# Rework of the routed feed-forward stage to produce the hidden layer already transposed, with per-tile expert weights staged by the Vector engine, plus a shorter mask lead and reordered gate logs

A Trainium2 kernel in raw Bass, reviewed for correctness before it was run.

## The reference

~~~python
import numpy as np
import jax
import jax.numpy as jnp
def _softmax(x, axis=-1):
    return jax.nn.softmax(x, axis=axis)
def _gelu(x):
    return jax.nn.gelu(x, approximate=True)
def _silu(x):
    return jax.nn.silu(x)
def _sigmoid(x):
    return jax.nn.sigmoid(x)
def _layernorm(x, axis=-1, eps=1e-05):
    m = jnp.mean(x, axis=axis, keepdims=True)
    v = jnp.var(x, axis=axis, keepdims=True)
    return (x - m) / jnp.sqrt(v + eps)
def _scatter_add(tgt, idx, src, axis=0):
    return tgt.at[idx].add(src)
def _segment_sum(src, seg, n):
    return jax.ops.segment_sum(src, seg, n)
kernel_name = 'mk_audio_tower_d1_tok_aud1d512_r4_1fe26c'
def setup_inputs(seed: int=0):
    np.random.seed(seed)
    _w = jnp.asarray
    def _rec_inputs():
        import jax
        import jax.numpy as jnp
        _rk = jax.random.key(seed)
        x = -0.00238186 + 1.00146 * jax.random.normal(jax.random.fold_in(_rk, 1), (64, 5000), jnp.float32)
        return x
    x = _rec_inputs()
    def _L0_tok_setup():
        import jax, jax.numpy as jnp
        import numpy as np
        B, E, G, P = (8, 16, 5000, 128)
        MASK_DENSITY = 0.1
        key = jax.random.key(seed)
        k_x, k_w, k_m = jax.random.split(key, 3)
        x = jax.random.normal(k_x, (B, G), dtype=jnp.float32)
        weight = jax.random.normal(k_w, (E, G, P), dtype=jnp.float32) * 0.01
        bias = jnp.zeros((E, P), dtype=jnp.float32)
        mask = (jax.random.uniform(k_m, (G, P)) < MASK_DENSITY).astype(jnp.float32)
        return {'x': x, 'weight': weight, 'bias': bias, 'mask': mask}
    _L0_tok_all = _L0_tok_setup()
    _L0_tok_in = {k: v for k, v in _L0_tok_all.items() if k in ('weight', 'bias', 'mask')}
    del _L0_tok_all
    def _L0_attn_setup():
        import jax, jax.numpy as jnp
        import numpy as np
        DIM = 128
        HEADS = 8
        DIM_HEAD = 64
        DIM_INNER = HEADS * DIM_HEAD
        FRAC_GRAD = 0.5
        SCALE = DIM_HEAD ** (-0.5)
        EPS_CUMPROD = 1e-10
        EPS_INV = 1e-08
        def _rms_norm(x, gamma):
            nrm = jnp.linalg.norm(x, axis=-1, keepdims=True)
            return x / jnp.maximum(nrm, 1e-12) * DIM ** 0.5 * gamma
        def _safe_cumprod(t, axis):
            t = jnp.clip(t, EPS_CUMPROD, 1.0)
            return jnp.exp(jnp.cumsum(jnp.log(t), axis=axis))
        key = jax.random.key(seed)
        ks = jax.random.split(key, 8)
        b, n = (2, 512)
        x = jax.random.normal(ks[0], (b, n, DIM), dtype=jnp.float32)
        gamma = jnp.ones((DIM,), dtype=jnp.float32)
        w_qkv = jax.random.normal(ks[1], (DIM, 3 * DIM_INNER), dtype=jnp.float32) * 0.02
        b_qkv = jnp.zeros((3 * DIM_INNER,), dtype=jnp.float32)
        w_a = jax.random.normal(ks[2], (DIM, DIM_INNER), dtype=jnp.float32) * 0.02
        b_a = jnp.full((DIM_INNER,), 2.0, dtype=jnp.float32)
        w_out = jax.random.normal(ks[3], (DIM_INNER, DIM), dtype=jnp.float32) * 0.02
        b_out = jnp.zeros((DIM,), dtype=jnp.float32)
        return {'x': x, 'gamma': gamma, 'w_qkv': w_qkv, 'b_qkv': b_qkv, 'w_a': w_a, 'b_a': b_a, 'w_out': w_out, 'b_out': b_out}
    _L0_attn_all = _L0_attn_setup()
    _L0_attn_in = {k: v for k, v in _L0_attn_all.items() if k in ('gamma', 'w_qkv', 'b_qkv', 'w_a', 'b_a', 'w_out', 'b_out')}
    del _L0_attn_all
    def _L0_ffn_setup():
        import jax, jax.numpy as jnp
        import numpy as np
        B, S, D, F, E = (4, 512, 128, 512, 8)
        key = jax.random.key(seed)
        k = jax.random.split(key, 5)
        x = jax.random.normal(k[0], (B, S, D), dtype=jnp.float32)
        Ws = jax.random.normal(k[1], (D, E), dtype=jnp.float32) * 0.02
        bs = jnp.zeros((E,), dtype=jnp.float32)
        W1 = jax.random.normal(k[2], (E, D, F), dtype=jnp.float32) * 0.02
        b1 = jnp.zeros((E, F), dtype=jnp.float32)
        W2 = jax.random.normal(k[3], (E, F, D), dtype=jnp.float32) * 0.02
        b2 = jnp.zeros((E, D), dtype=jnp.float32)
        return {'x': x, 'Ws': Ws, 'bs': bs, 'W1': W1, 'b1': b1, 'W2': W2, 'b2': b2}
    _L0_ffn_all = _L0_ffn_setup()
    _L0_ffn_in = {k: v for k, v in _L0_ffn_all.items() if k in ('Ws', 'bs', 'W1', 'b1', 'W2', 'b2')}
    del _L0_ffn_all
    return {'x': x, 'L0_tok_weight': _L0_tok_in['weight'], 'L0_tok_bias': _L0_tok_in['bias'], 'L0_tok_mask': _L0_tok_in['mask'], 'L0_attn_gamma': _L0_attn_in['gamma'], 'L0_attn_w_qkv': _L0_attn_in['w_qkv'], 'L0_attn_b_qkv': _L0_attn_in['b_qkv'], 'L0_attn_w_a': _L0_attn_in['w_a'], 'L0_attn_b_a': _L0_attn_in['b_a'], 'L0_attn_w_out': _L0_attn_in['w_out'], 'L0_attn_b_out': _L0_attn_in['b_out'], 'L0_ffn_Ws': _L0_ffn_in['Ws'], 'L0_ffn_bs': _L0_ffn_in['bs'], 'L0_ffn_W1': _L0_ffn_in['W1'], 'L0_ffn_b1': _L0_ffn_in['b1'], 'L0_ffn_W2': _L0_ffn_in['W2'], 'L0_ffn_b2': _L0_ffn_in['b2']}
def reference(x, L0_tok_weight, L0_tok_bias, L0_tok_mask, L0_attn_gamma, L0_attn_w_qkv, L0_attn_b_qkv, L0_attn_w_a, L0_attn_b_a, L0_attn_w_out, L0_attn_b_out, L0_ffn_Ws, L0_ffn_bs, L0_ffn_W1, L0_ffn_b1, L0_ffn_W2, L0_ffn_b2):
    import jax
    import jax.numpy as jnp
    def _L0_tok_ref(x, weight, bias, mask):
        import jax, jax.numpy as jnp
        import numpy as np
        B, E, G, P = (8, 16, 5000, 128)
        MASK_DENSITY = 0.1
        W = weight * mask[None, :, :]
        out = jnp.einsum('bg,egp->bep', x, W)
        return out + bias[None, :, :]
    def _L0_attn_ref(x, gamma, w_qkv, b_qkv, w_a, b_a, w_out, b_out):
        import jax, jax.numpy as jnp
        import numpy as np
        DIM = 128
        HEADS = 8
        DIM_HEAD = 64
        DIM_INNER = HEADS * DIM_HEAD
        FRAC_GRAD = 0.5
        SCALE = DIM_HEAD ** (-0.5)
        EPS_CUMPROD = 1e-10
        EPS_INV = 1e-08
        def _rms_norm(x, gamma):
            nrm = jnp.linalg.norm(x, axis=-1, keepdims=True)
            return x / jnp.maximum(nrm, 1e-12) * DIM ** 0.5 * gamma
        def _safe_cumprod(t, axis):
            t = jnp.clip(t, EPS_CUMPROD, 1.0)
            return jnp.exp(jnp.cumsum(jnp.log(t), axis=axis))
        b, n, _ = x.shape
        x = _rms_norm(x, gamma)
        qkv = x @ w_qkv + b_qkv
        qkv = qkv.reshape(b, n, 3, HEADS, DIM_HEAD).transpose(2, 0, 3, 1, 4)
        q, k, v = (qkv[0], qkv[1], qkv[2])
        q = q * SCALE
        a = (x @ w_a + b_a).reshape(b, n, HEADS, DIM_HEAD).transpose(0, 2, 1, 3)
        a = a * FRAC_GRAD + jax.lax.stop_gradient(a) * (1.0 - FRAC_GRAD)
        a = jax.nn.sigmoid(a)
        a_cum = _safe_cumprod(a, axis=-2)
        a_cum_inv = 1.0 / jnp.maximum(a_cum, EPS_INV)
        q = q * a_cum
        k = k * a_cum_inv
        sim = jnp.einsum('bhid,bhjd->bhij', q, k)
        causal_mask = jnp.triu(jnp.ones((n, n), dtype=bool), k=1)
        attn = jnp.where(causal_mask, 0.0, sim)
        out = jnp.einsum('bhij,bhjd->bhid', attn, v)
        out = out.transpose(0, 2, 1, 3).reshape(b, n, DIM_INNER)
        return out @ w_out + b_out
    def _L0_ffn_ref(x, Ws, bs, W1, b1, W2, b2):
        import jax, jax.numpy as jnp
        import numpy as np
        B, S, D, F, E = (4, 512, 128, 512, 8)
        Bb, Ss, Dd = x.shape
        xt = x.reshape(-1, Dd)
        logits = xt @ Ws + bs
        probs = jax.nn.softmax(logits, axis=-1)
        prob_max = jnp.max(probs, axis=-1)
        routes = jnp.argmax(probs, axis=-1)
        onehot = jax.nn.one_hot(routes, W1.shape[0], dtype=xt.dtype)
        def expert_ffn(w1, bb1, w2, bb2):
            h = jax.nn.gelu(xt @ w1 + bb1, approximate=False)
            return h @ w2 + bb2
        y = jax.vmap(expert_ffn)(W1, b1, W2, b2)
        out = jnp.einsum('te,etd->td', onehot, y)
        out = out * prob_max[:, None]
        return out.reshape(Bb, Ss, Dd)
    h = _L0_tok_ref(x, L0_tok_weight, L0_tok_bias, L0_tok_mask)
    h = h + _L0_attn_ref(_layernorm(h, axis=-1), L0_attn_gamma, L0_attn_w_qkv, L0_attn_b_qkv, L0_attn_w_a, L0_attn_b_a, L0_attn_w_out, L0_attn_b_out)
    h = h + _L0_ffn_ref(_layernorm(h, axis=-1), L0_ffn_Ws, L0_ffn_bs, L0_ffn_W1, L0_ffn_b1, L0_ffn_W2, L0_ffn_b2)
    return h
_drawn_inputs = setup_inputs
def setup_inputs(seed=0):
    import zlib
    import numpy as np
    out = dict(_drawn_inputs(seed))
    spreads = {'L0_tok_bias': (0.0, 0.1),
     'L0_attn_gamma': (1.0, 0.6),
     'L0_attn_b_qkv': (0.0, 0.1),
     'L0_attn_b_a': (2.0, 0.6),
     'L0_attn_b_out': (0.0, 0.1),
     'L0_ffn_bs': (0.0, 0.1),
     'L0_ffn_b1': (0.0, 0.51),
     'L0_ffn_b2': (0.0, 0.1)}
    factors = {'L0_attn_w_a': 8.0}
    for name, (base, spread) in spreads.items():
        noise = np.random.default_rng([zlib.crc32(name.encode()), seed]).standard_normal(out[name].shape)
        drawn = base * np.exp(spread * noise) if base else spread * noise
        out[name] = jnp.asarray(drawn.astype(out[name].dtype))
    for name, factor in factors.items():
        out[name] = (out[name] * factor).astype(out[name].dtype)
    return out
~~~

## The kernel before

This version passed the check below.

Parts that the change does not touch are left out, as marked.

~~~python
from contextlib import ExitStack
import concourse.bass as bass
from concourse import mybir
F32 = mybir.dt.float32
BF16 = mybir.dt.bfloat16
I32 = mybir.dt.int32
ALU = mybir.AluOpType
ACT = mybir.ActivationFunctionType
AX = mybir.AxisListType
P = 128
B = 64
E = 16
G = 5000
D = 128
HEADS = 8
DH = 64
INNER = HEADS * DH
HP = HEADS // 2
NX = 8
F = 512
FC = F // P
LN_EPS = 1e-5
NORM_FLOOR = 1e-12
SCALE = DH ** -0.5
A_FLOOR = 1e-10
INV_FLOOR = 1e-8
EH = E // 2
GT = G // P
GREM = G - GT * P
TC = 2
NCH = -(-(GT + 1) // TC)
SLOT = EH * TC * D
NSLOT = 5
UB = 16
NU = B // UB
NT = 2 * NU
NTOK = B * E
HTOK = NTOK // 2
TILES = NTOK // P + NX - 1
ROW = D + 4
NCONST = 14
NO_TOKEN = 4096.0
AHEAD = {"norm": 2, "gates": 3, "values": 2, "first": 2, "pair0": 2, "pair1": 2, "pair2": 2, "pair3": 1,
         "project": 2}
LEAD = 2
B1 = slice(0, F)
B2 = slice(F, F + D)
BV = slice(F + D, F + D + INNER)
BO = slice(F + D + INNER, F + D + INNER + D)
NBIAS = F + D + INNER + D
def build(nc, x_t, weight, tok_bias, mask, gamma, w_qkv, bq, bk, b_v, w_a, ba, w_out, b_out,
          w_s, b_s, w1, b1, w2, b2, out):
    ctx = ExitStack()
    with ctx:
        def sb(name, shape, dt=F32):
            return ctx.enter_context(nc.sbuf_tensor(name, shape, dt))
        def sem(name):
            return ctx.enter_context(nc.semaphore(name))
        xT = sb("xT", [P, GT + 1, B])
        maskt = sb("maskt", [P, GT + 1, D])
        ring = sb("ring", [P, NSLOT, SLOT])
        flat = ring[:, :, :].rearrange("p a b -> p (a b)")
        w1_sb = flat[:, 0:NX * F]
        w2_sb = flat[:, NX * F:2 * NX * F]
        wqkv_sb = sb("wqkv_sb", [P, 3 * INNER])
        wa_sb = sb("wa_sb", [P, INNER])
# ... lines 67 to 74 left out
        bs_bc = sb("bs_bc", [P, NX])
        ident = sb("ident", [P, P])
        mean_w = sb("mean_w", [P, P])
        sel0 = sb("sel0", [3 * NX, P], BF16)
# ... lines 79 to 86 left out
        before = sb("before", [P, NX, NX])
        tile_no = sb("tile_no", [P, TILES])
        pidx = sb("pidx", [P, 1], I32)
        pidx8 = sb("pidx8", [P, 1], I32)
# ... lines 91 to 102 left out
        xnT = sb("xnT", [P, HTOK])
        gl = sb("gl", [P, HP, HTOK])
        cum = sb("cum", [P, HP, HTOK])
        ginv = sb("ginv", [P, HP, HTOK])
        kraw = sb("kraw", [P, 2, HTOK])
        qraw = sb("qraw", [P, 2, HTOK])
        ks = sb("ks", [P, 2, HP, HTOK])
        qs = sb("qs", [P, 2, HTOK])
        vv = sb("vv", [P, 2, NU, INNER])
        att = sb("att", [P, 4, 2, HTOK])
# ... lines 113 to 126 left out
        ntile = sb("ntile", [P, NX])
        first = sb("first", [P, NX])
        last = sb("last", [P, NX])
        slot_f = sb("slot_f", [P, NT])
        slot_i = sb("slot_i", [P, NT], I32)
        owner_c = sb("owner_c", [P, TILES, NX])
        owner_f = sb("owner_f", [P, TILES])
        owner_i = sb("owner_i", [P, TILES], I32)
        bias_f = aoT[0:3 * NX, :, :].rearrange("p a b -> p (a b)")[:, 0:NBIAS]
        bias_r = att[0:3 * NX, 0:2, :, :].rearrange("p a b c -> p (a b c)")[:, 0:NBIAS]
        bias_p = [b[0:3 * NX, 0:2, :].rearrange("p a b -> p (a b)").bitcast(BF16)[:, 0:NBIAS] for b in (gl, cum, ginv)]
        bias_b = sb("bias_b", [3 * NX, NBIAS], BF16)
        pick = sb("pick", [3 * NX, TILES, P], BF16)
        srow = ks[:, :, :, :].rearrange("p a b c -> p (a b c)")[:, 0:TILES * ROW].rearrange("p (t r) -> p t r", r=ROW)
        sx = gl[:, 0, :].rearrange("p (a b) -> p a b", a=4)
        sxT = gl[:, 1, :].rearrange("p (a b) -> p a b", a=4)
        hid = cum[:, 0:2, :]
        hidT = cum[:, 2:4, :]
        fin = ginv[:, 0, :].rearrange("p (a b) -> p a b", a=4)
        fin0 = ginv[:, 1, :].rearrange("p (a b) -> p a b", a=4)
        dest_f = sb("dest_f", [P, TILES])
        dest = sb("dest", [P, TILES], I32)
        bank = [ctx.enter_context(nc.psum_tensor(f"bank{i}", [P, 512], F32)) for i in range(8)]
        h_rows = nc.dram_tensor("h_rows", [2, B, EH * D], F32, kind="Internal").ap()
        sorted_rows = nc.dram_tensor("sorted_rows", [TILES * P, ROW], F32, kind="Internal").ap()
        slot_in = [sem(f"slot_in{i}") for i in range(NSLOT)]
        x_in = sem("x_in")
        tokb_in = sem("tokb_in")
        small_in = sem("small_in")
        bias_in = sem("bias_in")
        bias_done = sem("bias_done")
        wa_in = sem("wa_in")
        wv_in = sem("wv_in")
        wqk_in = sem("wqk_in")
        wout_in = sem("wout_in")
        w1_in = sem("w1_in")
        w2_in = sem("w2_in")
        h_out = sem("h_out")
        res_in = sem("res_in")
# ... lines 166 to 207 left out
        colmean_ps = sem("colmean_ps")
        wc_done = sem("wc_done")
        lg_ps = sem("lg_ps")
        lm_done = sem("lm_done")
        ex_done = sem("ex_done")
        oh_done = sem("oh_done")
        rank_ps = sem("rank_ps")
        rank_done = sem("rank_done")
        cnt_ps = sem("cnt_ps")
        slot_done = sem("slot_done")
        owner_done = sem("owner_done")
        pick_done = sem("pick_done")
        sx_done = sem("sx_done")
        sxT_ps = sem("sxT_ps")
        sxT_done = sem("sxT_done")
        hid_ps = sem("hid_ps")
        hid_done = sem("hid_done")
        hidT_ps = sem("hidT_ps")
        hidT_done = sem("hidT_done")
        ffn_ps = sem("ffn_ps")
        fin0_done = sem("fin0_done")
        fin_done = sem("fin_done")
        dest_done = sem("dest_done")
        block = ctx.enter_context(nc.Block())
        def rows_of(c):
            ts = (GT - 1, GT) if c == 0 else range(TC * (c - 1), TC * c)
            return [(t, P if t < GT else GREM) for t in ts]
        def slot_in_count(n):
            total = 0
            for m in range(n % NSLOT, n + 1, NSLOT):
                h, c = divmod(m, NCH)
                dmas = 2 if c == 0 else 1
                total += 16 * dmas * (2 if h == 0 else 1)
            return total
        def masked_count(n):
            return sum(3 if m % NCH == 0 else 2 for m in range(n + 1))
        def chunk_view(n):
            return ring[:, n % NSLOT, :].rearrange("p (e t d) -> p e t d", e=EH, t=TC)
# ... lines 246 to 251 left out
        class Ahead:
            def __init__(self):
                self.next = NCH
            def after(self, stage, half):
                n0 = self.next
                if half == 0:
                    count = AHEAD[stage] if stage != "route" else 2 * NCH - n0
                    self.next = min(2 * NCH, n0 + count)
                return range(n0, self.next)
        def sim_group(half, hp, key_half):
# ... lines 262 to 265 left out
        def _(sp):
            def load_chunk(n):
                half, c = divmod(n, NCH)
                s = slot_in[n % NSLOT]
                if n >= NSLOT:
                    sp.wait_ge(used, n - NSLOT + 1)
                ts = [t for t, k in rows_of(c) if k == P]
                t0, t1 = ts[0], ts[-1] + 1
                v = chunk_view(n)
                if half == 0:
                    sp.dma_start(maskt[:, t0:t1, :], m_main[:, t0:t1, :]).then_inc(s, 16)
                sp.dma_start(v[:, :, 0:t1 - t0, :], w_main[:, half * EH:(half + 1) * EH, t0:t1, :]).then_inc(s, 16)
                if c == 0:
                    if half == 0:
                        sp.dma_start(maskt[0:GREM, GT, :], m_rest).then_inc(s, 16)
                    sp.dma_start(v[0:GREM, :, 1, :], w_rest[:, half * EH:(half + 1) * EH, :]).then_inc(s, 16)
            for n in range(2 * NCH):
                load_chunk(n)
                if n == 0:
                    sp.dma_start(xT[0:GREM, GT, :], x_rest).then_inc(x_in, 16)
                    sp.dma_start(xT[:, 0:GT, :], x_main).then_inc(x_in, 16)
                if n == NCH - 1:
                    sp.dma_start(wa_sb[:], w_a).then_inc(wa_in, 16)
                    sp.dma_start(wqkv_sb[:, 2 * INNER:3 * INNER], w_qkv[:, 2 * INNER:3 * INNER]).then_inc(wv_in, 16)
                if n == NCH:
                    sp.dma_start(wqkv_sb[:, 0:2 * INNER], w_qkv[:, 0:2 * INNER]).then_inc(wqk_in, 16)
                    sp.dma_start(wout_sb[:], w_out.rearrange("(c p) d -> p c d", p=P)).then_inc(wout_in, 16)
                if n == NCH + 8:
                    sp.wait_ge(const_pool, NCONST)
                    sp.dma_start(sorted_rows.rearrange("(t p) r -> p t r", p=P),
                                 zero_row[:].rearrange("p (a r) -> p a r", a=1).broadcast_to([P, TILES, ROW]))\
                        .then_inc(zeroed, 16)
            sp.wait_ge(used, 2 * NCH)
            sp.dma_start(w1_sb.rearrange("p (e f) -> p e f", e=NX), w1.rearrange("e d f -> d e f")).then_inc(w1_in, 16)
            sp.dma_start(w2_sb.rearrange("p (e c d) -> p e c d", e=NX, c=FC),
                         w2.rearrange("e (c p) d -> p e c d", p=P)).then_inc(w2_in, 16)
            sp.wait_ge(spread, 16 * NT)
            sp.wait_ge(ao_ps, 2 * HP)
            for j in range(TILES):
                if j >= 4:
                    sp.wait_ge(srow_in[j % 4], 16 * (j // 4))
                sp.dma_start(srow[:, j, :], sorted_rows[j * P:(j + 1) * P, :]).then_inc(srow_in[j % 4], 16)
        @block.gpsimd
        def _(pool):
            count = [0]
            def link(ins):
                count[0] += 1
                ins.then_inc(pool_step, 1)
                pool.wait_ge(pool_step, count[0])
            link(nc.gpsimd.memset(ident[:], 0.0))
            nc.gpsimd.affine_select(out=ident[:], in_=ident[:], compare_op=ALU.not_equal, fill=1.0, base=0,
                                    pattern=[[-1, P]], channel_multiplier=1).then_inc(const_pool, 1)
            nc.gpsimd.memset(ones_bf[:], 1.0).then_inc(const_pool, 1)
# ... lines 319 to 332 left out
            nc.gpsimd.memset(restart[:].rearrange("p (b e) -> p b e", e=EH)[:, :, 0:1], 0.0).then_inc(const_pool, 1)
            small = dict(allow_small_or_imprecise_dtypes=True)
            nc.gpsimd.iota(rev[:], [[-1, NX]], base=NX, channel_multiplier=0, **small).then_inc(const_pool, 1)
            nc.gpsimd.iota(steps[:], [[P, NX]], base=0, channel_multiplier=0, **small).then_inc(const_pool, 1)
            nc.gpsimd.iota(tile_no[:], [[1, TILES]], base=0, channel_multiplier=0, **small).then_inc(const_pool, 1)
            nc.gpsimd.iota(pidx[:], [[0, 1]], base=0, channel_multiplier=1).then_inc(const_pool, 1)
            link(nc.gpsimd.memset(before[:], 1.0))
# ... lines 340 to 362 left out
            for t in range(NT):
                pool.indirect_dma_start(out=sorted_rows, out_offset=bass.IndirectOffsetOnAxis(ap=slot_i[:, t:t + 1], axis=0),
                                        in_=rows[:, t, :], in_offset=None).then_inc(spread, 16)
            pool.wait_ge(dest_done, 1)
            out_rows = out.rearrange("b e d -> (b e) d")
            for j in range(TILES):
                pool.wait_ge(fin_done, j + 1)
                pool.indirect_dma_start(out=out_rows, out_offset=bass.IndirectOffsetOnAxis(ap=dest[:, j:j + 1], axis=0),
                                        in_=fin[:, j % 4, :], in_offset=None,
                                        bounds_check=NTOK - 1, oob_is_err=False).then_inc(stored[j % 4], 16)
            for k in range(4):
                pool.wait_ge(stored[k], 16 * len(range(k, TILES, 4)))
        @block.scalar
        def _(act):
# ... lines 377 to 384 left out
            for i in range(3):
                act.dma_start(bias_f[i * NX:(i + 1) * NX, B1], b1).then_inc(bias_in, 16)
                act.dma_start(bias_f[i * NX:(i + 1) * NX, B2], b2).then_inc(bias_in, 16)
            act.dma_start(bias_f[:, BV], b_v.broadcast_to([3 * NX, INNER])).then_inc(bias_in, 16)
# ... lines 389 to 392 left out
            for half in range(2):
# ... lines 394 to 399 left out
                def gate(g):
                    act.wait_ge(gate_cum, 2 * half + g + 1)
                    nc.scalar.activation(gl[:, 2 * g:2 * g + 2, :], cum[:, 2 * g:2 * g + 2, :], ACT.Exp, scale=-1.0)\
                        .then_inc(gate_a, 1)
                    act.wait_ge(gate_cap, 2 * half + g + 1)
                    nc.scalar.activation(ginv[:, 2 * g:2 * g + 2, :], ginv[:, 2 * g:2 * g + 2, :], ACT.Exp)\
                        .then_inc(gate_inv, 1)
                def gate_log(g):
                    act.wait_ge(gate_clip, 2 * half + g + 1)
                    nc.scalar.activation(gl[:, 2 * g:2 * g + 2, :], gl[:, 2 * g:2 * g + 2, :], ACT.Ln)\
                        .then_inc(gate_ln, 1)
                def values(u):
# ... lines 412 to 416 left out
                    if i >= 2:
                        act.wait_ge(k_done, i - 1)
                    nc.scalar.activation(kraw[:, i % 2, :], bank[2][:], ACT.Identity, bias=bk_sb[:, hp:hp + 1])\
                        .then_inc(k_raw, 1)
                    act.wait_ge(q_ps, i + 1)
                    if i >= 2:
                        act.wait_ge(q_done, i - 1)
                    nc.scalar.activation(qraw[:, i % 2, :], bank[3][:], ACT.Identity, bias=bq_sb[:, hp:hp + 1])\
                        .then_inc(q_raw, 1)
                for hp in range(HP):
                    act.wait_ge(gate_ps, half * HP + hp + 1)
                    if half and hp == 0:
                        act.wait_ge(q_done, HP)
                    if half == 0 and hp == 0:
                        act.wait_ge(bias_done, 1)
                    nc.scalar.activation(gl[:, hp, :], bank[4 + hp][:], ACT.Exp, scale=-1.0,
                                         bias=nba_sb[:, hp:hp + 1]).then_inc(gate_exp, 1)
                values(0)
                values(1)
                gate_log(0)
                gate_log(1)
                values(2)
                values(3)
                key_query(0)
                gate(0)
                key_query(1)
                gate(1)
                for hp in range(HP):
                    if hp + 2 < HP:
                        key_query(hp + 2)
                    i = half * HP + hp
                    act.wait_ge(ao_ps, i + 1)
                    if half and hp == 0:
                        act.wait_ge(y_ps, half)
                    nc.scalar.activation(aoT[:, hp, :], bank[1][:], ACT.Copy).then_inc(ao_done, 1)
                act.wait_ge(h1T_ps, half + 1)
                nc.scalar.activation(h1T[:], bank[1][:], ACT.Copy).then_inc(h1T_done, 1)
                act.wait_ge(lm_done, half + 1)
                nc.scalar.activation(ex[:], lg[:], ACT.Exp).then_inc(ex_done, 1)
            def take_xT(j):
                act.wait_ge(sxT_ps, j + 1)
                if j >= 4:
                    act.wait_ge(hid_ps, j - 3)
                nc.scalar.activation(sxT[:, j % 4, :], bank[j % 2][:, 0:P], ACT.Copy).then_inc(sxT_done, 1)
            take_xT(0)
            take_xT(1)
            for j in range(TILES):
                act.wait_ge(hid_ps, j + 1)
                if j >= 2:
                    act.wait_ge(hidT_ps, j - 1)
                nc.scalar.activation(hid[:, j % 2, :], bank[2 + j % 2][:], ACT.Gelu).then_inc(hid_done, 1)
                if j + 2 < TILES:
                    take_xT(j + 2)
        @block.vector
        def _(dve):
            count = [0]
            ahead = Ahead()
            def link(ins):
                count[0] += 1
                ins.then_inc(dve_step, 1)
                dve.wait_ge(dve_step, count[0])
            def mask_chunk(n):
                half, c = divmod(n, NCH)
                dve.wait_ge(slot_in[n % NSLOT], slot_in_count(n))
                v = chunk_view(n)
                ts = [t for t, k in rows_of(c) if k == P]
                t0, w = ts[0], len(ts)
# ... lines 484 to 522 left out
            def bias_parts(step):
# ... lines 524 to 530 left out
                elif step == 2:
                    link(nc.vector.tensor_scalar(bias_r, bias_p[0], part[0:3 * NX, 0:1], None, ALU.mult))
                    link(nc.vector.scalar_tensor_tensor(bias_r, bias_p[1], part[0:3 * NX, 1:2], bias_r,
                                                        ALU.mult, ALU.add))
                else:
                    nc.vector.scalar_tensor_tensor(bias_b[:], bias_p[2], part[0:3 * NX, 2:3], bias_r,
                                                   ALU.mult, ALU.add).then_inc(bias_done, 1)
            for n in range(NCH):
                if n == 3:
                    constants()
                if 6 <= n < 10:
                    bias_parts(n - 6)
                if n == 11:
                    dve.wait_ge(colmean_ps, 1)
                    nc.vector.tensor_tensor(wc_sb[:], ws_sb[:], bank[3][:, 0:NX], ALU.subtract).then_inc(wc_done, 1)
                mask_chunk(n)
            dve.wait_ge(tokb_in, 16 * 4)
            for n in range(NCH, NCH + LEAD):
                mask_chunk(n)
            for half in range(2):
                def after(stage):
                    for n in ahead.after(stage, half):
                        if n + LEAD < 2 * NCH:
                            mask_chunk(n + LEAD)
                dve.wait_ge(used, NCH * (half + 1))
                if half:
                    dve.wait_ge(h_out, 32)
                nc.vector.tensor_tensor(hraw[:].rearrange("p u d -> p (u d)"), bank[0][:], tokb_bc[:, half, :],
                                        ALU.add).then_inc(raw_done, 1)
                dve.wait_ge(raw_done, half + 1)
                moments(lambda u: hraw[:, u, :], stats)
                floor = NORM_FLOOR ** 2 / D
                link(nc.vector.tensor_scalar(tiny[:, :, 0], mv[:, :, 1], LN_EPS, floor, ALU.add, ALU.mult))
                nc.vector.tensor_tensor(tiny[:, :, 1], mv[:, :, 1], tiny[:, :, 0], ALU.max).then_inc(var_done, 1)
                dve.wait_ge(scale_done, half + 1)
                for u in range(NU):
                    nc.vector.tensor_scalar(xn[:, u, :], hraw[:, u, :], mv[:, u, 0:1], scale[:, u:u + 1],
                                            ALU.subtract, ALU.mult).then_inc(xn_done, 1)
                after("norm")
                for g in range(2):
                    gs = gl[:, 2 * g:2 * g + 2, :]
                    dve.wait_ge(gate_exp, half * HP + 2 * g + 2)
                    nc.vector.tensor_scalar(gs, gs, 1.0, 1.0 / A_FLOOR, ALU.add, ALU.min).then_inc(gate_clip, 1)
                after("gates")
                for g in range(2):
                    gs = gl[:, 2 * g:2 * g + 2, :]
                    cs = cum[:, 2 * g:2 * g + 2, :]
                    dve.wait_ge(gate_ln, 2 * half + g + 1)
                    if half:
                        gv = gs.rearrange("p c (b e) -> p c b e", e=EH)[:, :, :, 0]
                        cv = cs.rearrange("p c (b e) -> p c b e", e=EH)[:, :, :, EH - 1]
                        dve.wait_ge(gate_cum, 2)
                        link(nc.vector.tensor_tensor(gv, gv, cv, ALU.add))
                        dve.wait_ge(gate_a, 2)
                    nc.vector.tensor_tensor_scan(cs.rearrange("p c t -> p (c t)"), restart[:],
                                                 gs.rearrange("p c t -> p (c t)"), 0.0, ALU.mult, ALU.add)\
# ... lines 587 to 592 left out
                def scaled_key_query(hp):
# ... lines 594 to 599 left out
                    if i >= 2:
                        dve.wait_ge(sim_ps, sim_group((i - 2) // HP, (i - 2) % HP, (i - 2) // HP) + 1)
                    nc.vector.tensor_tensor(qs[:, i % 2, :], qraw[:, i % 2, :], gl[:, hp, :], ALU.mult).then_inc(q_done, 1)
                def mask_scores(hp):
                    for key_half in range(half + 1):
# ... lines 605 to 668 left out
            link(nc.vector.tensor_reduce(slot_f[:], rank[:], AX.X, ALU.add))
            nc.vector.tensor_copy(slot_i[:], slot_f[:]).then_inc(slot_done, 1)
            link(nc.vector.tensor_tensor(last[:], first[:], ntile[:], ALU.add))
            link(nc.vector.tensor_tensor(owner_c[:], tile_no[:].rearrange("p (t a) -> p t a", a=1).broadcast_to([P, TILES, NX]),
                                         last[:].rearrange("p (a x) -> p a x", a=1).broadcast_to([P, TILES, NX]), ALU.is_ge))
            link(nc.vector.tensor_reduce(owner_f[:], owner_c[:], AX.X, ALU.add))
            link(nc.vector.tensor_scalar_min(owner_f[:], owner_f[:], float(NX - 1)))
            nc.vector.tensor_copy(owner_i[:], owner_f[:]).then_inc(owner_done, 1)
            nc.vector.tensor_scalar(pick[:], owner_f[0:3 * NX, :].rearrange("p (t a) -> p t a", a=1)
                                    .broadcast_to([3 * NX, TILES, P]), pmod_f[0:3 * NX, 0:1], None, ALU.is_equal)\
                .then_inc(pick_done, 1)
            def normalise(j):
                dve.wait_ge(srow_in[j % 4], 16 * (j // 4 + 1))
                if j >= 4:
                    dve.wait_ge(sxT_ps, j - 3)
                nc.vector.tensor_scalar(sx[:, j % 4, :], srow[:, j, 0:D], srow[:, j, D:D + 1], srow[:, j, D + 1:D + 2],
                                        ALU.subtract, ALU.mult).then_inc(sx_done, 1)
            def take_hidT(j):
                dve.wait_ge(hidT_ps, j + 1)
                if j >= 2:
                    dve.wait_ge(ffn_ps, j - 1)
                nc.vector.tensor_copy(hidT[:, j % 2, :], bank[4 + j % 2][:]).then_inc(hidT_done, 1)
            def finish(j):
                dve.wait_ge(ffn_ps, j + 1)
                if j >= 4:
                    dve.wait_ge(stored[j % 4], 16 * (j // 4))
                nc.vector.scalar_tensor_tensor(fin[:, j % 4, :], bank[6 + j % 2][:, 0:D], srow[:, j, D + 2:D + 3],
                                               srow[:, j, 0:D], ALU.mult, ALU.add).then_inc(fin_done, 1)
            normalise(0)
            normalise(1)
            for j in range(TILES + 2):
                if j + 2 < TILES:
                    normalise(j + 2)
                if j == 1:
                    for k in range(4):
                        dve.wait_ge(srow_in[k], 16 * len(range(k, TILES, 4)))
                    link(nc.vector.tensor_scalar_add(dest_f[:], srow[:, :, D + 3], NO_TOKEN))
                    nc.vector.tensor_copy(dest[:], dest_f[:]).then_inc(dest_done, 1)
                if 1 <= j < TILES + 1:
                    take_hidT(j - 1)
                if j >= 2:
                    finish(j - 2)
        @block.tensor
        def _(pe):
            ahead = Ahead()
            def multiply_chunk(n):
                half, c = divmod(n, NCH)
                if n == NCH:
                    pe.wait_ge(raw_done, 1)
                pe.wait_ge(masked, masked_count(n))
                v = chunk_view(n)
                for i, (t, k) in enumerate(rows_of(c)):
                    for s in range(2):
                        mm = nc.tensor.matmul(bank[0][s * B:(s + 1) * B, :], xT[0:k, t, :],
                                              v[0:k, s * NU:(s + 1) * NU, i, :],
                                              start=(t == GT - 1), stop=(t == GT - 2), tile_position=(0, s * B))
                mm.then_inc(used, 1)
            pe.wait_ge(x_in, 32)
            for n in range(NCH):
                if n == 5:
                    pe.wait_ge(const_pool, NCONST)
                    pe.wait_ge(small_in, 16 * 6)
                    nc.tensor.matmul(bank[3][:, 0:NX], mean_w[:], ws_sb[:], start=True, stop=True).then_inc(colmean_ps, 1)
                multiply_chunk(n)
            pe.wait_ge(bias_done, 1)
            pe.wait_ge(const_dve, 2)
            pe.wait_ge(wc_done, 1)
            for half in range(2):
# ... lines 737 to 741 left out
                for u in range(NU):
                    pe.wait_ge(xn_done, half * NU + u + 1)
                    mm = nc.tensor.transpose(bank[1][:, u * P:(u + 1) * P], xn[:, u, :], ident[:])
                mm.then_inc(xnT_ps, 1)
                after("norm")
                pe.wait_ge(xnT_done, half + 1)
# ... lines 748 to 750 left out
                for hp in range(HP):
                    nc.tensor.matmul(bank[4 + hp][:], wa_sb[:, hp * P:(hp + 1) * P], xnT[:], start=True, stop=True)\
                        .then_inc(gate_ps, 1)
                after("gates")
                pe.wait_ge(wv_in, 16)
                for u in range(NU):
# ... lines 757 to 759 left out
                    elif half:
                        pe.wait_ge(h1_done if u == 0 else lm_done, half)
                    nc.tensor.matmul(bank[2 + u % 2][:], xnT[:, u * P:(u + 1) * P], wqkv_sb[:, 2 * INNER:3 * INNER],
                                     start=True, stop=False)
                    nc.tensor.matmul(bank[2 + u % 2][:], sel0[:], bias_b[:, BV], start=False, stop=True).then_inc(v_ps, 1)
                def keys_queries(hp):
                    i = half * HP + hp
                    if hp == 0:
                        pe.wait_ge(v_done, (half + 1) * NU)
                    else:
                        pe.wait_ge(k_raw, i)
                    nc.tensor.matmul(bank[2][:], wqkv_sb[:, INNER + hp * P:INNER + (hp + 1) * P], xnT[:],
                                     start=True, stop=True).then_inc(k_ps, 1)
                    if hp:
                        pe.wait_ge(q_raw, i)
                    nc.tensor.matmul(bank[3][:], wqkv_sb[:, hp * P:(hp + 1) * P], xnT[:],
                                     start=True, stop=True).then_inc(q_ps, 1)
                def scores(hp):
                    i = half * HP + hp
                    pe.wait_ge(k_done, i + 1)
                    pe.wait_ge(q_done, i + 1)
                    for key_half in range(half + 1):
# ... lines 782 to 785 left out
                        for u in range(NU):
                            for odd in range(2):
                                r = slice(odd * DH, (odd + 1) * DH)
                                mm = nc.tensor.matmul(bank[4 + 2 * (n % 2) + odd][:, u * P:(u + 1) * P],
                                                      ks[r, key_half, hp, u * P:(u + 1) * P],
                                                      qs[r, i % 2, u * P:(u + 1) * P],
                                                      start=True, stop=True, tile_position=(odd * DH, 0))
                        mm.then_inc(sim_ps, 1)
                def mix(hp):
                    i = half * HP + hp
# ... lines 796 to 800 left out
                    for u in range(NU):
                        for key_half in range(half + 1):
                            n = sim_group(half, hp, key_half)
                            for odd in range(2):
                                h = 2 * hp + odd
                                mm = nc.tensor.matmul(bank[1][odd * DH:(odd + 1) * DH, u * P:(u + 1) * P],
                                                      vv[:, key_half, u, h * DH:(h + 1) * DH],
                                                      att[:, n % 4, odd, u * P:(u + 1) * P],
                                                      start=(key_half == 0), stop=(key_half == half),
                                                      tile_position=(0, odd * DH))
                    mm.then_inc(ao_ps, 1)
                pe.wait_ge(wqk_in, 16)
                keys_queries(0)
# ... lines 814 to 826 left out
                pe.wait_ge(k_raw, HP * (half + 1))
                nc.tensor.matmul(bank[2][:].rearrange("p (u d) -> p u d", u=NU), sel0[:],
                                 bias_b[:, BO].rearrange("p (a d) -> p a d", a=1).broadcast_to([3 * NX, NU, D]),
                                 start=True, stop=False)
                for u in range(NU):
                    for hp in range(HP):
                        mm = nc.tensor.matmul(bank[2][:, u * P:(u + 1) * P], aoT[:, hp, u * P:(u + 1) * P],
                                              wout_sb[:, hp, :], start=False, stop=(u == NU - 1 and hp == HP - 1))
                mm.then_inc(y_ps, 1)
                after("project")
                pe.wait_ge(h1_done, half + 1)
                for u in range(NU):
                    mm = nc.tensor.transpose(bank[1][:, u * P:(u + 1) * P], rows[:, half * NU + u, 0:D], ident[:])
                mm.then_inc(h1T_ps, 1)
                pe.wait_ge(h1T_done, half + 1)
                pe.wait_ge(q_raw, HP * (half + 1))
                for u in range(NU):
                    mm = nc.tensor.matmul(bank[3][:, u * NX:(u + 1) * NX], h1T[:, u * P:(u + 1) * P], wc_sb[:],
                                          start=True, stop=True)
                mm.then_inc(lg_ps, 1)
                after("route")
            pe.wait_ge(oh_done, 2)
            for t in range(NT):
                nc.tensor.matmul(bank[2][:, 0:NX], ones_bf[:], ohb[:, t, :], start=(t == 0), stop=(t == NT - 1))
            ohf = ohb[:].rearrange("p t x -> p (t x)")
            mm = nc.tensor.matmul(bank[3][:, 0:NT * NX], earlier[:], ohf, start=True, stop=False)
            for k in range(1, NT):
                mm = nc.tensor.matmul(bank[3][:, k * NX:NT * NX], ones_bf[:], ohf[:, 0:(NT - k) * NX],
                                      start=False, stop=(k == NT - 1))
            mm.then_inc(rank_ps, 1)
            pe.wait_ge(owner_done, 1)
            owner = [pe.value_load(owner_i[0:1, j:j + 1], min_val=0, max_val=NX - 1) for j in range(TILES)]
            pe.wait_ge(pick_done, 1)
            def transpose_rows(j):
                pe.wait_ge(sx_done, j + 1)
                if j >= 2:
                    pe.wait_ge(sxT_done, j - 1)
                nc.tensor.transpose(bank[j % 2][:, 0:P], sx[:, j % 4, :], ident[:]).then_inc(sxT_ps, 1)
            def expand(j):
                pe.wait_ge(sxT_done, j + 1)
                if j >= 2:
                    pe.wait_ge(hid_done, j - 1)
                o = bank[2 + j % 2][:]
                nc.tensor.matmul(o, sxT[:, j % 4, :], w1_sb[:, bass.ds(owner[j] * F, F)], start=True, stop=False)
                nc.tensor.matmul(o, pick[:, j, :], bias_b[:, B1], start=False, stop=True).then_inc(hid_ps, 1)
            def turn(j):
                pe.wait_ge(hid_done, j + 1)
                if j >= 2:
                    pe.wait_ge(hidT_done, j - 1)
                for c in range(FC):
                    mm = nc.tensor.transpose(bank[4 + j % 2][:, c * P:(c + 1) * P], hid[:, j % 2, c * P:(c + 1) * P],
                                             ident[:])
                mm.then_inc(hidT_ps, 1)
            def contract(j):
                pe.wait_ge(hidT_done, j + 1)
                if j >= 2:
                    pe.wait_ge(fin_done, j - 1)
                o = bank[6 + j % 2][:, 0:D]
                nc.tensor.matmul(o, pick[:, j, :], bias_b[:, B2], start=True, stop=False)
                for c in range(FC):
                    mm = nc.tensor.matmul(o, hidT[:, j % 2, c * P:(c + 1) * P],
                                          w2_sb[:, bass.ds(owner[j] * F + c * D, D)], start=False, stop=(c == FC - 1))
                mm.then_inc(ffn_ps, 1)
            pe.wait_ge(w1_in, 16)
            pe.wait_ge(w2_in, 16)
            transpose_rows(0)
            transpose_rows(1)
            for j in range(TILES + 1):
                if j < TILES:
                    expand(j)
                if j + 2 < TILES:
                    transpose_rows(j + 2)
                if j >= 1:
                    contract(j - 1)
                if j < TILES:
                    turn(j)
def kernel(x, L0_tok_weight, L0_tok_bias, L0_tok_mask, L0_attn_gamma, L0_attn_w_qkv, L0_attn_b_qkv, L0_attn_w_a,
           L0_attn_b_a, L0_attn_w_out, L0_attn_b_out, L0_ffn_Ws, L0_ffn_bs, L0_ffn_W1, L0_ffn_b1, L0_ffn_W2,
           L0_ffn_b2):
    import numpy as np
    import concourse.bacc as bacc
    from concourse.bass_utils import run_bass_kernel_spmd
    def by_partition(v):
        return np.ascontiguousarray(np.asarray(v).reshape(-1, P).T)
    bqkv = np.asarray(L0_attn_b_qkv)
    arrays = {
        "x_t": np.ascontiguousarray(np.asarray(x).T),
        "weight": np.asarray(L0_tok_weight),
        "tok_bias": np.asarray(L0_tok_bias),
        "mask": np.asarray(L0_tok_mask),
        "gamma": by_partition(L0_attn_gamma),
        "w_qkv": np.asarray(L0_attn_w_qkv),
        "bq": by_partition(bqkv[0:INNER]),
# ... lines 920 to 928 left out
        "b1": np.asarray(L0_ffn_b1),
        "w2": np.asarray(L0_ffn_W2),
        "b2": np.asarray(L0_ffn_b2),
    }
    nc = bacc.Bacc("TRN2", target_bir_lowering=False, num_devices=1)
    feeds, aps = {}, {}
    for name, a in arrays.items():
        feeds[f"in_{name}"] = np.ascontiguousarray(a)
        aps[name] = nc.dram_tensor(f"in_{name}", a.shape, mybir.dt.from_np(a.dtype), kind="ExternalInput").ap()
    aps["out"] = nc.dram_tensor("out_tower", (B, E, D), F32, kind="ExternalOutput").ap()
# ... lines 939 to 942 left out
~~~

## The change

The feed-forward stage drops its four transposes per tile and the PSUM evacuation after them. The first matmul now has the weights as the stationary operand, so the hidden layer comes out with hidden units on partitions and goes straight into the second matmul. The Vector engine reads each tile's expert index and copies that expert's W1 and W2 into one of three fixed buffers, so the Tensor engine needs no register-held addresses. W2 is loaded with long contiguous runs, the masking of second-half chunks runs one chunk ahead instead of two, and the gate logarithms come before the value evacuations.

~~~diff
--- before.py
+++ after.py
@@ -41,9 +41,9 @@
 NCONST = 14
 NO_TOKEN = 4096.0
 AHEAD = {"norm": 2, "gates": 3, "values": 2, "first": 2, "pair0": 2, "pair1": 2, "pair2": 2, "pair3": 1,
          "project": 2}
-LEAD = 2
+LEAD = 1
 B1 = slice(0, F)
 B2 = slice(F, F + D)
 BV = slice(F + D, F + D + INNER)
 BO = slice(F + D + INNER, F + D + INNER + D)
@@ -140,9 +140,10 @@
         srow = ks[:, :, :, :].rearrange("p a b c -> p (a b c)")[:, 0:TILES * ROW].rearrange("p (t r) -> p t r", r=ROW)
         sx = gl[:, 0, :].rearrange("p (a b) -> p a b", a=4)
         sxT = gl[:, 1, :].rearrange("p (a b) -> p a b", a=4)
         hid = cum[:, 0:2, :]
-        hidT = cum[:, 2:4, :]
+        w1_now = [gl[:, 2, :], gl[:, 3, :], qs[:, 0, :]]
+        w2_now = [cum[:, 2, :], cum[:, 3, :], qs[:, 1, :]]
         fin = ginv[:, 0, :].rearrange("p (a b) -> p a b", a=4)
         fin0 = ginv[:, 1, :].rearrange("p (a b) -> p a b", a=4)
         dest_f = sb("dest_f", [P, TILES])
         dest = sb("dest", [P, TILES], I32)
@@ -221,10 +222,9 @@
         sxT_ps = sem("sxT_ps")
         sxT_done = sem("sxT_done")
         hid_ps = sem("hid_ps")
         hid_done = sem("hid_done")
-        hidT_ps = sem("hidT_ps")
-        hidT_done = sem("hidT_done")
+        w_now = sem("w_now")
         ffn_ps = sem("ffn_ps")
         fin0_done = sem("fin0_done")
         fin_done = sem("fin_done")
         dest_done = sem("dest_done")
@@ -296,10 +296,10 @@
                                  zero_row[:].rearrange("p (a r) -> p a r", a=1).broadcast_to([P, TILES, ROW]))\
                         .then_inc(zeroed, 16)
             sp.wait_ge(used, 2 * NCH)
             sp.dma_start(w1_sb.rearrange("p (e f) -> p e f", e=NX), w1.rearrange("e d f -> d e f")).then_inc(w1_in, 16)
-            sp.dma_start(w2_sb.rearrange("p (e c d) -> p e c d", e=NX, c=FC),
-                         w2.rearrange("e (c p) d -> p e c d", p=P)).then_inc(w2_in, 16)
+            sp.dma_start(w2_sb.rearrange("p (e f) -> p e f", e=NX),
+                         w2.rearrange("e (p c) d -> p e (c d)", c=FC)).then_inc(w2_in, 16)
             sp.wait_ge(spread, 16 * NT)
             sp.wait_ge(ao_ps, 2 * HP)
             for j in range(TILES):
                 if j >= 4:
@@ -430,12 +430,12 @@
                     if half == 0 and hp == 0:
                         act.wait_ge(bias_done, 1)
                     nc.scalar.activation(gl[:, hp, :], bank[4 + hp][:], ACT.Exp, scale=-1.0,
                                          bias=nba_sb[:, hp:hp + 1]).then_inc(gate_exp, 1)
+                gate_log(0)
+                gate_log(1)
                 values(0)
                 values(1)
-                gate_log(0)
-                gate_log(1)
                 values(2)
                 values(3)
                 key_query(0)
                 gate(0)
@@ -462,9 +462,9 @@
             take_xT(1)
             for j in range(TILES):
                 act.wait_ge(hid_ps, j + 1)
                 if j >= 2:
-                    act.wait_ge(hidT_ps, j - 1)
+                    act.wait_ge(ffn_ps, j - 1)
                 nc.scalar.activation(hid[:, j % 2, :], bank[2 + j % 2][:], ACT.Gelu).then_inc(hid_done, 1)
                 if j + 2 < TILES:
                     take_xT(j + 2)
         @block.vector
@@ -544,10 +544,8 @@
                     dve.wait_ge(colmean_ps, 1)
                     nc.vector.tensor_tensor(wc_sb[:], ws_sb[:], bank[3][:, 0:NX], ALU.subtract).then_inc(wc_done, 1)
                 mask_chunk(n)
             dve.wait_ge(tokb_in, 16 * 4)
-            for n in range(NCH, NCH + LEAD):
-                mask_chunk(n)
             for half in range(2):
                 def after(stage):
                     for n in ahead.after(stage, half):
                         if n + LEAD < 2 * NCH:
@@ -565,8 +563,11 @@
                 dve.wait_ge(scale_done, half + 1)
                 for u in range(NU):
                     nc.vector.tensor_scalar(xn[:, u, :], hraw[:, u, :], mv[:, u, 0:1], scale[:, u:u + 1],
                                             ALU.subtract, ALU.mult).then_inc(xn_done, 1)
+                if half == 0:
+                    for n in range(NCH, NCH + LEAD):
+                        mask_chunk(n)
                 after("norm")
                 for g in range(2):
                     gs = gl[:, 2 * g:2 * g + 2, :]
                     dve.wait_ge(gate_exp, half * HP + 2 * g + 2)
@@ -682,33 +683,39 @@
                 if j >= 4:
                     dve.wait_ge(sxT_ps, j - 3)
                 nc.vector.tensor_scalar(sx[:, j % 4, :], srow[:, j, 0:D], srow[:, j, D:D + 1], srow[:, j, D + 1:D + 2],
                                         ALU.subtract, ALU.mult).then_inc(sx_done, 1)
-            def take_hidT(j):
-                dve.wait_ge(hidT_ps, j + 1)
-                if j >= 2:
-                    dve.wait_ge(ffn_ps, j - 1)
-                nc.vector.tensor_copy(hidT[:, j % 2, :], bank[4 + j % 2][:]).then_inc(hidT_done, 1)
+            owner = [dve.value_load(owner_i[0:1, j:j + 1], min_val=0, max_val=NX - 1) for j in range(TILES)]
+            def take_weights(j):
+                if j == 0:
+                    dve.wait_ge(w1_in, 16)
+                    dve.wait_ge(w2_in, 16)
+                if j >= 3:
+                    dve.wait_ge(hid_ps, j - 2)
+                    dve.wait_ge(ffn_ps, j - 2)
+                nc.vector.tensor_copy(w1_now[j % 3], w1_sb[:, bass.ds(owner[j] * F, F)]).then_inc(w_now, 1)
+                nc.vector.tensor_copy(w2_now[j % 3], w2_sb[:, bass.ds(owner[j] * F, F)]).then_inc(w_now, 1)
             def finish(j):
                 dve.wait_ge(ffn_ps, j + 1)
                 if j >= 4:
                     dve.wait_ge(stored[j % 4], 16 * (j // 4))
                 nc.vector.scalar_tensor_tensor(fin[:, j % 4, :], bank[6 + j % 2][:, 0:D], srow[:, j, D + 2:D + 3],
                                                srow[:, j, 0:D], ALU.mult, ALU.add).then_inc(fin_done, 1)
+            take_weights(0)
+            take_weights(1)
             normalise(0)
             normalise(1)
-            for j in range(TILES + 2):
+            for j in range(TILES + 1):
                 if j + 2 < TILES:
                     normalise(j + 2)
-                if j == 1:
+                    take_weights(j + 2)
+                if j == 0:
                     for k in range(4):
                         dve.wait_ge(srow_in[k], 16 * len(range(k, TILES, 4)))
                     link(nc.vector.tensor_scalar_add(dest_f[:], srow[:, :, D + 3], NO_TOKEN))
                     nc.vector.tensor_copy(dest[:], dest_f[:]).then_inc(dest_done, 1)
-                if 1 <= j < TILES + 1:
-                    take_hidT(j - 1)
-                if j >= 2:
-                    finish(j - 2)
+                if j >= 1:
+                    finish(j - 1)
         @block.tensor
         def _(pe):
             ahead = Ahead()
             def multiply_chunk(n):
@@ -853,43 +860,36 @@
             for k in range(1, NT):
                 mm = nc.tensor.matmul(bank[3][:, k * NX:NT * NX], ones_bf[:], ohf[:, 0:(NT - k) * NX],
                                       start=False, stop=(k == NT - 1))
             mm.then_inc(rank_ps, 1)
-            pe.wait_ge(owner_done, 1)
-            owner = [pe.value_load(owner_i[0:1, j:j + 1], min_val=0, max_val=NX - 1) for j in range(TILES)]
             pe.wait_ge(pick_done, 1)
             def transpose_rows(j):
                 pe.wait_ge(sx_done, j + 1)
                 if j >= 2:
                     pe.wait_ge(sxT_done, j - 1)
                 nc.tensor.transpose(bank[j % 2][:, 0:P], sx[:, j % 4, :], ident[:]).then_inc(sxT_ps, 1)
             def expand(j):
                 pe.wait_ge(sxT_done, j + 1)
+                pe.wait_ge(w_now, 2 * j + 2)
                 if j >= 2:
                     pe.wait_ge(hid_done, j - 1)
-                o = bank[2 + j % 2][:]
-                nc.tensor.matmul(o, sxT[:, j % 4, :], w1_sb[:, bass.ds(owner[j] * F, F)], start=True, stop=False)
-                nc.tensor.matmul(o, pick[:, j, :], bias_b[:, B1], start=False, stop=True).then_inc(hid_ps, 1)
-            def turn(j):
+                w1v = w1_now[j % 3].rearrange("p (f c) -> p c f", c=FC)
+                b1v = bias_b[:, B1].rearrange("p (f c) -> p c f", c=FC)
+                for c in range(FC):
+                    o = bank[2 + j % 2][:, c * P:(c + 1) * P]
+                    nc.tensor.matmul(o, b1v[:, c, :], pick[:, j, :], start=True, stop=False)
+                    mm = nc.tensor.matmul(o, w1v[:, c, :], sxT[:, j % 4, :], start=False, stop=True)
+                mm.then_inc(hid_ps, 1)
+            def contract(j):
                 pe.wait_ge(hid_done, j + 1)
-                if j >= 2:
-                    pe.wait_ge(hidT_done, j - 1)
-                for c in range(FC):
-                    mm = nc.tensor.transpose(bank[4 + j % 2][:, c * P:(c + 1) * P], hid[:, j % 2, c * P:(c + 1) * P],
-                                             ident[:])
-                mm.then_inc(hidT_ps, 1)
-            def contract(j):
-                pe.wait_ge(hidT_done, j + 1)
                 if j >= 2:
                     pe.wait_ge(fin_done, j - 1)
                 o = bank[6 + j % 2][:, 0:D]
                 nc.tensor.matmul(o, pick[:, j, :], bias_b[:, B2], start=True, stop=False)
                 for c in range(FC):
-                    mm = nc.tensor.matmul(o, hidT[:, j % 2, c * P:(c + 1) * P],
-                                          w2_sb[:, bass.ds(owner[j] * F + c * D, D)], start=False, stop=(c == FC - 1))
+                    mm = nc.tensor.matmul(o, hid[:, j % 2, c * P:(c + 1) * P], w2_now[j % 3][:, c * D:(c + 1) * D],
+                                          start=False, stop=(c == FC - 1))
                 mm.then_inc(ffn_ps, 1)
-            pe.wait_ge(w1_in, 16)
-            pe.wait_ge(w2_in, 16)
             transpose_rows(0)
             transpose_rows(1)
             for j in range(TILES + 1):
                 if j < TILES:
@@ -897,10 +897,8 @@
                 if j + 2 < TILES:
                     transpose_rows(j + 2)
                 if j >= 1:
                     contract(j - 1)
-                if j < TILES:
-                    turn(j)
 def kernel(x, L0_tok_weight, L0_tok_bias, L0_tok_mask, L0_attn_gamma, L0_attn_w_qkv, L0_attn_b_qkv, L0_attn_w_a,
            L0_attn_b_a, L0_attn_w_out, L0_attn_b_out, L0_ffn_Ws, L0_ffn_bs, L0_ffn_W1, L0_ffn_b1, L0_ffn_W2,
            L0_ffn_b2):
     import numpy as np
~~~

## The check

The check is the build for the chip, then a run in the instruction-level simulator with its race detector on. The run must end, and the outputs must be finite and agree with the reference within bounds. The ways it can end:

A. it passes
B. a data race: two accesses to the same memory (SBUF, PSUM or DRAM) that nothing orders, a PSUM bank conflict among them
C. a semaphore race: a wait that different increments can meet, or an increment or clear that is not ordered with a wait and can change what the wait sees
D. deadlock or hang: instructions wait on each other for ever, whether the build finds the cycle, the simulator stops, or the run times out
E. NaN or inf turns up in an output or on the way
F. wrong values: finite, but they differ from the reference by more than the check allows
G. a read of memory that was never written or still holds another tile's data, or an access out of bounds
H. the build refuses the kernel: no space, an operand or instruction that the hardware rules do not allow, or a check of the builder such as low-precision accumulation
I. the chip stops the program with an error

## The review, before the run

**Expert index (least trusted).** `owner_i` is written by `nc.vector.tensor_copy(owner_i[:], owner_f[:]).then_inc(owner_done, 1)`. Its reader used to be PE, behind `pe.wait_ge(owner_done, 1)`. That wait is deleted, and the reader is now `owner = [dve.value_load(owner_i[0:1, j:j+1], ...)]` on the Vector queue.

Between write and read stands only the `pick` instruction, which increments `pick_done` and is not waited on by DVE. No visible line waits on `owner_done` any more. The last DVE self-wait is the `link` on `tensor_scalar_min(owner_f...)`, which comes before the copy and so does not cover it.

Program order on one queue does not close this. The Trainium skill's VectorE page says the pipeline drain does not make a same-engine read-after-write safe. Its PSUM page says sequencer instructions wait only for dispatch of earlier engine work, not completion. A register load is such a reader.

The rest of the kernel follows that rule. Visible DVE read-after-write pairs go through `link` or a self-wait, even the distant `dve.wait_ge(gate_cum, 2)`. Here 15 loads read bytes of a write that nothing orders before them. If the load really ran early, the register would hold unwritten bits, perhaps outside 0..7.

**Staging buffers.** `take_weights(j)` for j >= 3 waits `hid_ps` and `ffn_ps` at j-2, so `expand(j-3)` and `contract(j-3)` have finished with slot j%3. `expand(j)` waits `w_now` 2j+2, matching two increments per tile. The ring is read after `w1_in` and `w2_in`.

The aliases look clean. `gl[:,2:4]` and `cum[:,2:4]` were last touched by ACT before the `gate_a` results DVE consumes. `qs` was last read by `scores(3)`, whose `sim_ps` the score masking needs.

**Feed-forward loops.** DVE trip j runs `normalise(j+2)`, then `take_weights(j+2)`, which needs `contract(j-1)`. PE trip j runs `expand(j)`, `transpose_rows(j+2)`, `contract(j-1)`. These need weights from DVE trip j-2, `sx_done` j+3 given before the DVE wait, and `finish(j-3)` from DVE trip j-2. There is no cycle through j = 14.

ACT reuses `hid` slot j%2 after `ffn_ps` j-1, that is after `contract(j-2)`. `expand(j)` reuses its bank after `hid_done` j-1. Banks 6 and 7 are guarded by `fin_done`.

**PSUM groups.** Four groups share one bank, each `start=True` then `start=False, stop=True` in sequence. A later start clears bits over the bank but not data, and no closed group is accumulated again.

**Layout.** `"p (f c) -> p c f"` gives hidden unit 4f+c in chunk c, partition f. W2 loaded as `"e (p c) d -> p e (c d)"` holds row 4p+c at column c*D. The b1 view has the same order. Shapes are [128,128] by [128,128], and [24,128] by [24,128] for bias. `pick` is constant over tokens, so it works on either side. The dtypes per matmul are unchanged.

**LEAD = 1.** NCH is 20. Chunk 20 is masked after `xn_done`, and the stages mask 21 to 39. The stage counts sum to 18 and "route" takes the last two. PE now needs its second chunk masked in the same stage on DVE. For norm, gates and project, the visible waits ahead of the DVE stage come from work PE issued earlier. The pair stages are partly not shown; a small deadlock risk remains.

**Gate logs first.** `gate_log` needs `gate_clip`, which needs only `gate_exp`. PE's value matmuls for u >= 2 wait later, without a cycle.

**Others.** `dest_done` moves to trip 0, and the row loads need nothing from DVE inside this loop. PE's `pick_done` still covers the earlier reads of banks 2 and 3.

Chances: A 13%, B 73%, C 1%, D 4%, E 1%, F 2%, G 4%, H 1%, I 1%.

Forecast: B

## The result

The version failed with a data race.

~~~text
RaceCondition: Single-core race (core 0)
READ(owner_i) without proper synchronization with prior op WRITE(owner_i) which is DVE instruction #247, but this READ is only synchronized with DVE instructions through #246.
Prior Instruction I-1024 : DVE TensorCopy wait:S[dve_step]>=87 out=[dt.int32@owner_i_set:[[15, 128], [1, 15]]] in=[dt.float32@owner_f_set:[[15, 128], [1, 15]]]  update:S[owner_done]++1
Current Instruction I-1027 : DVE TensorLoad out=[R[DVE_tmp_load_owner_i_1026]] in=[dt.int32@owner_i_set:[[15, 1], [1, 1]]] 
~~~

## The repair

A later version passed the same check. Against the failing version:

~~~diff
--- before.py
+++ after.py
@@ -678,18 +678,19 @@
             nc.vector.tensor_scalar(pick[:], owner_f[0:3 * NX, :].rearrange("p (t a) -> p t a", a=1)
                                     .broadcast_to([3 * NX, TILES, P]), pmod_f[0:3 * NX, 0:1], None, ALU.is_equal)\
                 .then_inc(pick_done, 1)
             def normalise(j):
                 dve.wait_ge(srow_in[j % 4], 16 * (j // 4 + 1))
                 if j >= 4:
                     dve.wait_ge(sxT_ps, j - 3)
                 nc.vector.tensor_scalar(sx[:, j % 4, :], srow[:, j, 0:D], srow[:, j, D:D + 1], srow[:, j, D + 1:D + 2],
                                         ALU.subtract, ALU.mult).then_inc(sx_done, 1)
+            dve.wait_ge(owner_done, 1)
             owner = [dve.value_load(owner_i[0:1, j:j + 1], min_val=0, max_val=NX - 1) for j in range(TILES)]
             def take_weights(j):
                 if j == 0:
                     dve.wait_ge(w1_in, 16)
                     dve.wait_ge(w2_in, 16)
                 if j >= 3:
                     dve.wait_ge(hid_ps, j - 2)
                     dve.wait_ge(ffn_ps, j - 2)
                 nc.vector.tensor_copy(w1_now[j % 3], w1_sb[:, bass.ds(owner[j] * F, F)]).then_inc(w_now, 1)
~~~

## Why

**The fault.** The change moved the reader of `owner_i` from the Tensor engine to the Vector engine and dropped the wait that protected it. The writer did not change: `nc.vector.tensor_copy(owner_i[:], owner_f[:]).then_inc(owner_done, 1)`.

Before the change, PE ran `pe.wait_ge(owner_done, 1)` and then its `value_load` list. Both lines are deleted. In their place DVE runs `owner = [dve.value_load(owner_i[0:1, j:j + 1], ...) for j in range(TILES)]` with no wait on `owner_done` in front. The copy still raises `owner_done`, but no visible line waits for it.

**How the message comes about.** In DVE code order the relevant steps are:

1. `link(nc.vector.tensor_scalar_min(owner_f[:], ...))` increments `dve_step`, and DVE waits for the new count.
2. The copy into `owner_i` runs. The tool prints it as a TensorCopy with `wait:S[dve_step]>=87` and `update:S[owner_done]++1`. It raises `owner_done`, not `dve_step`, so it is outside the `link` chain.
3. The `pick` instruction reads `owner_f` and raises `pick_done`. DVE does not wait on that semaphore.
4. The register loads read `owner_i`. The tool prints one as a TensorLoad into `R[DVE_tmp_load_owner_i_1026]`.

The last wait DVE passes before the loads is the one in step 1, and it vouches only for the instructions up to that `tensor_scalar_min`. This matches the tool: the write is DVE instruction #247, and the read is "only synchronized with DVE instructions through #246". Sharing a queue does not count as an order between a write's completion and a later read.

**The repair.** It adds one line, `dve.wait_ge(owner_done, 1)`, directly before the `value_load` list. The copy into `owner_i` is the only visible instruction that increments `owner_done`, and it does so once. A count of 1 therefore means that the copy has finished.

All `TILES` = 1024/128 + 8 − 1 = 15 loads follow the wait on the same queue, so one line covers them all. It cannot block, since the copy stands earlier in DVE order and needs nothing from the code behind the wait.

This cures the fault: it adds the missing order on the true producer. It is the deleted PE wait, placed on the engine that now reads.

**What is not involved.** The repair leaves the rest of the change as it was, and that version passed the same check. So the transposed hidden layer, the `w1_now` and `w2_now` staging, the W2 layout, `LEAD = 1` and the reordered gate logs are not the fault: together they pass the check once the wait is in place.

**What is not settled.** The report names one load and prints no column offset, so it does not say which tile's index was read. Whether each of the other loads would be reported as well is not run. No output values are shown for the failing version, so it is not known whether the simulated load returned a wrong index.

## On a chip

Harm is possible but nothing shown proves it: if the load overtook the copy, the register would hold whatever `owner_i` held before, and a tile could take the wrong expert's weights or an address outside `w1_sb` and `w2_sb`. The Trainium skill's VectorE page measured stale same-engine reads without a semaphore, but also found that one intervening DVE op removes the effect, and `pick` stands between here. A register load as the reader is not covered by that measurement, so the risk on silicon stays open.

## The review in hindsight

The review was right and put the faulty place first. The deciding step was following the deleted `pe.wait_ge(owner_done, 1)` to its new reader. It then asked which wait covers the copy, and found that the last `link` "comes before the copy and so does not cover it". That is the #246 against #247 of the message.

Its argument about the chip has two weak points. "A register load is such a reader" is stated as fact, yet nothing quoted shows how a `value_load` on DVE is dispatched. It also cited the VectorE rule on same-engine reads after writes without the exception that one intervening DVE op removed the measured staleness. It had itself named `pick` as standing between write and read. Neither point affects the forecast, because the checker asks for a semaphore order and there was none.

## What to carry to other kernels

When a reader moves from one engine to another, list every wait deleted on the old engine and find its counterpart on the new one, even when the new engine is also the writer. In a kernel with manual semaphores, a write followed by a read on the same queue still needs a wait or an explicit drain that covers the completion of the write; a register load counts as a read. A semaphore that is still incremented but that nothing waits on any more may point to a lost order and should be checked.
